# A change to a kernel

A Trainium2 kernel in raw Bass. Each change is traced through the code before it is run; then its result is given, and at the end why.

## The inputs

From the reference program:

~~~python
kernel_name = 'mk_adaln_d1_jaxref_r8_d071d9'
_drawn_inputs = setup_inputs
def setup_inputs(seed: int=0):
    np.random.seed(seed)
    _w = jnp.asarray
    def _L0_attn_setup():
        import jax, jax.numpy as jnp
        import numpy as np
        BLOCK_H = 32
        BLOCK_W = 32
        N_FEAT = 512
        K_FEAT = 512
        key = jax.random.key(seed)
        k1, k2, k3 = jax.random.split(key, 3)
        data = jax.random.normal(k1, (4, 128, K_FEAT), dtype=jnp.float32)
        weight = jax.random.normal(k2, (N_FEAT, K_FEAT), dtype=jnp.float32) * 0.02
        nb, kb = (N_FEAT // BLOCK_H, K_FEAT // BLOCK_W)
        block_pattern = jax.random.randint(k3, (nb, kb), 0, 2, dtype=jnp.int32)
        mask = jnp.repeat(jnp.repeat(block_pattern, BLOCK_H, axis=0), BLOCK_W, axis=1)
        return {'data': data, 'weight': weight, 'mask': mask}
    _L0_attn_in = _L0_attn_setup()
    def _L0_ffn_setup():
        import jax, jax.numpy as jnp
        import numpy as np
        HIDDEN = 512
        INTER = 1376
        SPARSITY = 0.5
        def _ternary_weight(key, out_dim, in_dim, sparsity):
            k_mask, k_sign = jax.random.split(key)
            nonzero = jax.random.bernoulli(k_mask, 1.0 - sparsity, (out_dim, in_dim))
            sign = jnp.where(jax.random.bernoulli(k_sign, 0.5, (out_dim, in_dim)), 1.0, -1.0)
            return (nonzero * sign).astype(jnp.float32)
        key = jax.random.key(seed)
        kx, kg, ku, kd, ksg, ksu, ksd = jax.random.split(key, 7)
        x = jax.random.normal(kx, (4, 256, HIDDEN), dtype=jnp.float32)
        Wg = _ternary_weight(kg, INTER, HIDDEN, SPARSITY)
        Wu = _ternary_weight(ku, INTER, HIDDEN, SPARSITY)
        Wd = _ternary_weight(kd, HIDDEN, INTER, SPARSITY)
        ag = jax.random.uniform(ksg, (INTER,), dtype=jnp.float32, minval=0.5, maxval=1.5) / np.sqrt(HIDDEN)
        au = jax.random.uniform(ksu, (INTER,), dtype=jnp.float32, minval=0.5, maxval=1.5) / np.sqrt(HIDDEN)
        ad = jax.random.uniform(ksd, (HIDDEN,), dtype=jnp.float32, minval=0.5, maxval=1.5) / np.sqrt(INTER)
        return {'x': x, 'Wg': Wg, 'Wu': Wu, 'Wd': Wd, 'ag': ag, 'au': au, 'ad': ad}
    _L0_ffn_in = _L0_ffn_setup()
    _L0_c = _w((lambda *s: np.random.randn(*s).astype(np.float32) * 0.05)(2, 512))
    _L0_wmod = _w((lambda *s: np.random.randn(*s).astype(np.float32) * 0.05)(512, 6 * 512) * 512 ** (-0.5))
    _d = {'L0_attn_data': _L0_attn_in['data'], 'L0_attn_weight': _L0_attn_in['weight'], 'L0_attn_mask': _L0_attn_in['mask'], 'L0_ffn_Wg': _L0_ffn_in['Wg'], 'L0_ffn_Wu': _L0_ffn_in['Wu'], 'L0_ffn_Wd': _L0_ffn_in['Wd'], 'L0_ffn_ag': _L0_ffn_in['ag'], 'L0_ffn_au': _L0_ffn_in['au'], 'L0_ffn_ad': _L0_ffn_in['ad'], 'L0_c': _L0_c, 'L0_wmod': _L0_wmod}
    _x0 = _d['L0_attn_data']
    _d['L0_attn_data'] = jax.random.normal(jax.random.fold_in(jax.random.key(seed), 1), (2, 512, 512), dtype=_x0.dtype)
    del _x0
    return _d
def setup_inputs(seed=0):
    import zlib
    import numpy as np
    out = dict(_drawn_inputs(seed))
    spreads = {}
    factors = {'L0_ffn_ag': 3.044, 'L0_ffn_au': 3.55, 'L0_ffn_ad': 3.581}
    for name, (base, spread) in spreads.items():
        noise = np.random.default_rng([zlib.crc32(name.encode()), seed]).standard_normal(out[name].shape)
        drawn = base * np.exp(spread * noise) if base else spread * noise
        out[name] = jnp.asarray(drawn.astype(out[name].dtype))
    for name, factor in factors.items():
        out[name] = (out[name] * factor).astype(out[name].dtype)
    return out
~~~

## The kernel

This version passes the check below. Parts that the changes do not touch are left out, as marked.

~~~python
from contextlib import ExitStack
import concourse.bass as bass
from concourse import mybir
F32 = mybir.dt.float32
F32R = mybir.dt.float32r
I32 = mybir.dt.int32
U16 = mybir.dt.uint16
U8 = mybir.dt.uint8
ALU = mybir.AluOpType
ACT = mybir.ActivationFunctionType
AX_X = mybir.AxisListType.X
AX_XY = mybir.AxisListType.XY
P = 128
D = 512
KT = D // P
NB = 2
TT = 4
SEQ = TT * P
F = 1376
C = -(-F // P)
FT = F - (C - 1) * P
BLK = 32
NBLK = D // BLK
EPS = 1e-5
GATE_MIN = 0.25
STEPS = NB * C
WARM_UP = 17
BY_POOL = TT
SETS = 4
SET_OF = [0, 1, 1, 2]
GATE_AT = 2 * KT
BLK_BANK = [7, 6, 7, 7]
MOST = 3 * KT
H1_CHUNK = C + -NB * KT * SEQ // (3 * D)
TURN_CHUNK = H1_CHUNK - 4
GRP = P // BLK
XN_FIRST = 2 * TT
MOVES = [(i, j) for i in range(P // BLK) for j in range(P // BLK) if i != j]
BY_SYNC = 7
LAG = 2
FIRST_ALONE = [0, 3]
HELD = 4
HALF = D // 2
SHIFT = BLK + NB
CHECKS_AT = {0: 1, 1: 1, 2: 1, 3: 1, 4: 1, 5: 1}
GROUPS = [(0, 4), (4, C - HELD), (C - HELD, C)]
GROUP_OF = [g for g, (a, b) in enumerate(GROUPS) for _ in range(a, b)]
def gu_bank(s, u):
    return 3 if (s, u) == (1, 1) else (2 * s + u + 2) % 3
def adaln_block(nc, x, att_w, att_mask, cond, mod_ln1, mod_ln2, mod_gate, w_gu, w_gu_tail, w_down,
                scales, scales_tail, down_scale, out):
    with ExitStack() as ctx:
        def sb(name, shape, dt=F32):
            return ctx.enter_context(nc.sbuf_tensor(name, shape, dt))
        def sem(name):
            return ctx.enter_context(nc.semaphore(name))
        xt = sb("xt", [P, NB * TT, D])
        xn = sb("xn", [P, TT, D])
        ht = sb("ht", [P, NB, KT, 2, SEQ], F32R)
        hbuf = sb("hbuf", [P, 2, SEQ])
        awork = sb("awork", [P, KT, D])
        maskt = sb("maskt", [P, KT, D], I32)
        in_split = sb("in_split", [P, 3, 2, D], F32R)
        modw = sb("modw", [P, 3, KT, D])
        rows = sb("rows", [P, 3, P])
        wffn = sb("wffn", [P, C, 3 * D])
        whi_gu = sb("whi_gu", [P, 2, 2 * D], F32R)
        whi_dn = sb("whi_dn", [P, 3, D], F32R)
        junk = sb("junk", [P, 3 * D], U8)
        scal = sb("scal", [P, C, 2])
        adc = sb("adc", [P, KT])
        gcol = sb("gcol", [P, 2, KT, NB])
        gscr = sb("gscr", [P, 2, KT, NB])
        gfin = sb("gfin", [P, 2, BLK])
        gturn = sb("gturn", [P, 2, BLK])
        gate_line = nc.dram_tensor("gate_line", (2, NB, KT, P), F32, kind="Internal").ap()
        condt = sb("condt", [P, KT, NB])
        sc = sb("sc", [P, KT, MOST * SHIFT])
        ident = sb("ident", [P, P])
        blkones = sb("blkones", [P, P])
        onerow = sb("onerow", [P, 1])
        onecol = sb("onecol", [P, 1])
        msum = sb("msum", [P, KT, NBLK])
        keep = sb("keep", [P, KT, NBLK])
        colv = sb("colv", [P, 2, KT, NB])
        modc = sb("modc", [P, 2, KT, 4])
        bns = sb("bns", [P, 2 * NB, TT, 6])
        mv = sb("mv", [P, 2 * NB, TT, 2])
        veps = sb("veps", [P, 2 * NB, TT])
        rstd = sb("rstd", [P, 2 * NB, TT])
        mhalf = sb("mhalf", [P, TT])
        chk = sb("chk", [P, C])
        flagv = sb("flagv", [P, len(GROUPS)], F32R)
        onecol_r = sb("onecol_r", [P, 2], F32R)
        flags = sb("flags", [1, len(GROUPS)], I32)
        gates = maskt[:, :, :].bitcast(F32)
        early = wffn[:, TURN_CHUNK:H1_CHUNK, :].rearrange("p c n -> p (c n)")
        xq0 = early[:, 0:TT * D].rearrange("p (j n) -> p j n", n=TT * P)
        xb0 = early[:, TT * D:2 * TT * D].rearrange("p (i n) -> p i n", n=D)
        xturn = early[:, 2 * TT * D:3 * TT * D].rearrange("p (k s) -> p k s", s=SEQ)
        xq = modw[:, 0, :, :].rearrange("p t (j k c) -> p t j k c", j=P // BLK, k=KT)
        xb = modw[:, 1, :, :].rearrange("p t (i k c) -> p t i k c", i=P // BLK, k=KT)
        h1 = wffn[:, H1_CHUNK:C, :].rearrange("p c n -> p (c n)")[:, 0:NB * KT * SEQ]\
            .rearrange("p (b k t) -> p b k t", b=NB, k=KT)
        silu_g = awork[:, 0:2, :]
        inner = awork[:, 2:4, :]
        def raw_gu(c, u, k):
            return wffn[:, c, (u * KT + k) * P:(u * KT + k + 1) * P]
        def raw_d(c):
            return wffn[:, c, 2 * D:3 * D]
        def whi_d(s):
            return ht[:, 0, 1, 0, :] if s == STEPS - 1 else whi_dn[:, s % 3, :]
        def inner_part(s, part):
            return ht[:, 0, 0, part, :] if s == STEPS - 1 else in_split[:, s % 3, part, :]
        bank = [ctx.enter_context(nc.psum_tensor(f"bank{i}", [P, D], F32)) for i in range(8)]
# ... lines 116 to 119 left out
        d_mask = [sem(f"d_mask{k}") for k in range(KT)]
        d_ln2 = [sem(f"d_ln2_{k}") for k in range(2)]
        d_gate = [sem(f"d_gate{k}") for k in range(2)]
        d_ffn = [sem(f"d_ffn{c}") for c in range(C)]
# ... lines 124 to 130 left out
        silu_c = sem("silu_c")
        rows_done = sem("rows_done")
        rows_copied = sem("rows_copied")
        cols_done = sem("cols_done")
# ... lines 135 to 168 left out
        flag_done = sem("flag_done")
        flag_ok = sem("flag_ok")
        ones_r_ok = sem("ones_r_ok")
# ... lines 172 to 175 left out
        silu_ok = sem("silu_ok")
        inner_ok = sem("inner_ok")
        in_hi = sem("in_hi")
        in_lo = sem("in_lo")
        down_mm = sem("down_mm")
        acc_mm = sem("acc_mm")
        acc_read = sem("acc_read")
        out_ok = sem("out_ok")
        out_last = sem("out_last")
        half_mm = sem("half_mm")
        half_read = sem("half_read")
        def wait_down(eng, s):
            if s % C == C - 1:
                eng.wait_ge(acc_mm, TT * (s // C + 1))
            else:
                eng.wait_ge(down_mm, s - s // C + 1)
        def move_first(eng, n):
            i, j = MOVES[n]
            eng.dma_start(xb0[BLK * j:BLK * (j + 1), i, :], xq0[BLK * i:BLK * (i + 1), j, :])\
               .then_inc(d_turn[j], 16)
        def store_gate(eng, layer):
            eng.wait_ge(gturn_ok, layer + 1)
            line = gate_line[layer].rearrange("b k i -> (b k) i")
            for g in range(GRP):
                eng.dma_start(line[:, g * BLK:(g + 1) * BLK], gturn[BLK * g:BLK * g + NB * KT, layer, :])\
                   .then_inc(d_line[layer], 16)
        block = ctx.enter_context(nc.Block())
        @block.sync
        def _(sp):
            for t in range(TT):
                sp.dma_start(xt[:, t, :], x[t * P:(t + 1) * P, :]).then_inc(d_x[t], 16)
            def load_mask(k):
                sp.dma_start(maskt[:, k, :], att_mask[k * P:(k + 1) * P, :]).then_inc(d_mask[k], 16)
            def load_ln1(k):
                sp.dma_start(modw[:, k // 2, 2 * (k % 2):2 * (k % 2) + 2, :], mod_ln1[k])\
                  .then_inc(d_ln1[k], 16)
            def load_att(k):
                sp.dma_start(awork[:, k, :], att_w[k * P:(k + 1) * P, :]).then_inc(d_att[k], 16)
            def load_x(t):
                sp.dma_start(xt[:, t, :], x[t * P:(t + 1) * P, :]).then_inc(d_x[t], 16)
            load_mask(0)
            load_ln1(0)
            load_att(0)
            load_ln1(1)
            load_ln1(2)
            load_mask(1)
            load_att(1)
            for t in range(TT, NB * TT):
                load_x(t)
            load_mask(2)
            load_att(2)
            load_ln1(3)
            sp.dma_start(modw[:, 2, :, :], mod_gate[0]).then_inc(d_gate[0], 16)
            load_mask(3)
            load_att(3)
            sp.wait_ge(rows_done, 2)
            sp.dma_start(modw[:, 0, :, :], mod_ln2[0]).then_inc(d_ln2[0], 16)
            sp.wait_ge(xn_ok, XN_FIRST + TT)
            for n in range(BY_SYNC):
                move_first(sp, n)
            sp.wait_ge(rows_done, 3)
            sp.dma_start(modw[:, 1, :, :], mod_ln2[1]).then_inc(d_ln2[1], 16)
            sp.dma_start(modw[:, 2, :, :], mod_gate[1]).then_inc(d_gate[1], 16)
            for c in range(C):
                if c == TURN_CHUNK:
                    sp.wait_ge(h_ok, 2 * TT)
                if c == H1_CHUNK:
                    sp.wait_ge(att_done, NB * TT)
                if c < C - 1:
                    sp.dma_start(wffn[:, c, 0:2 * D], w_gu[c]).then_inc(d_ffn[c], 16)
                    sp.dma_start(raw_d(c), w_down[c * P:(c + 1) * P, :]).then_inc(d_ffn[c], 16)
                else:
                    sp.wait_ge(tail_zero, 1)
                    sp.dma_start(wffn[:, c, 0:2 * D].rearrange("p (n i) -> p n i", i=P)[:, :, 0:FT],
                                 w_gu_tail).then_inc(d_ffn[c], 16)
                    sp.dma_start(wffn[0:FT, c, 2 * D:3 * D], w_down[c * P:F, :])\
                      .then_inc(d_ffn[c], 16)
            sp.wait_ge(xn_ok, XN_FIRST + 3 * TT)
            for j in range(P // BLK):
                for i in range(P // BLK):
                    sp.dma_start(modw[BLK * j:BLK * (j + 1), 1, :, i * P:(i + 1) * P],
                                 modw[BLK * i:BLK * (i + 1), 0, :, j * P:(j + 1) * P]).then_inc(d_blocks[j], 16)
            store_gate(sp, 1)
            sp.wait_ge(d_line[1], 16 * GRP)
            sp.wait_ge(msum_ok, KT)
            sp.dma_start(gates[:, NB:2 * NB, :].rearrange("p b n -> p (b n)"),
                         gate_line[1].rearrange("b k i -> (b k i)").partition_broadcast(P))\
              .then_inc(d_gates, 16)
            for n in range(BY_POOL):
                sp.wait_ge(out_ok, n + 1)
                sp.dma_start(out[n * P:(n + 1) * P, :], xt[:, n, :]).then_inc(d_out, 16)
            sp.wait_ge(d_out, 16 * (NB * TT + 1))
        @block.gpsimd
        def _(pool):
            pool.memset(ident[:, :], 0.0).then_inc(ident_z, 1)
            pool.memset(mhalf[:, :], -0.5).then_inc(ident_z, 1)
            pool.wait_ge(ident_z, 2)
            pool.affine_select(out=ident[:, :], in_=ident[:, :], compare_op=ALU.not_equal, fill=1.0,
                               base=0, pattern=[[-1, P]], channel_multiplier=1).then_inc(ident_ok, 1)
            def inverse_deviation(q, half):
                two = slice(2 * half, 2 * half + 2)
                pool.wait_ge(veps_ok, 2 * q + half + 1)
                pool.tensor_tensor(rstd[:, q, two], veps[:, q, two], mhalf[:, 0:2], ALU.pow)\
                    .then_inc(rstd_ok, 1)
            def mask_weights(k):
                pool.wait_ge(d_att[k], 16)
                pool.wait_ge(keep_ok, k + 1)
                w = awork[:, k, :].rearrange("p (b i) -> p b i", i=BLK)
                pool.tensor_tensor(w, w, keep[:, k, :].unsqueeze(2).to_broadcast([P, NBLK, BLK]),
                                   ALU.mult).then_inc(masked, 1)
            def add_to_x(b, t):
                n = b * TT + t
                pool.wait_ge(att_read, n + 1)
                pool.tensor_tensor(xt[:, n, :], xt[:, n, :], xn[:, t, :], ALU.add).then_inc(x1_ok, 1)
            inverse_deviation(0, 0)
# ... lines 291 to 310 left out
        def _(act):
# ... lines 312 to 318 left out
            act.activation(sc[:, :, :].rearrange("p j (i m) -> p j i m", m=SHIFT)[:, :, :, 0:NB],
                           condt[:, :, :].unsqueeze(2).to_broadcast([P, KT, MOST, NB]), ACT.Silu)\
               .then_inc(silu_c, 1)
            def copy_rows(n):
                act.wait_ge(rows_done, n + 1)
                if n == 0:
                    act.wait_ge(consts_ok, 6)
                if n == 3:
                    act.wait_ge(cols_done, 1)
                act.activation(rows[:, n % 3, :], bank[2 if n == 3 else 6][:, 0:P], ACT.Identity,
                               bias=onerow[:, 0:1]).then_inc(rows_copied, 1)
            def copy_gate(n, src):
                act.wait_ge(gate_done, n + 1)
                act.wait_ge(msum_ok, KT)
                act.activation(gates[:, n, :], src[:, :], ACT.Copy).then_inc(gate_ok, 1)
            def modulate(n):
                q, k = divmod(n, KT)
                layer, b = divmod(q, NB)
                act.wait_ge(xt_done, n + 1)
                act.wait_ge(modc_ok, SETS if layer else SET_OF[k] + 1)
                if q < 2:
                    dst = h1[:, b, k, :]
                else:
                    dst = hbuf[:, n % 2, :]
                    if n >= 10:
                        act.wait_ge(h_lo, n - 9)
                src = [bank[4 + n % 2][:, :], xturn[:, k, :], bank[n % 2][:, :], xn[:, k, :]][q]
                part = slice(0, SEQ)
                if n in FIRST_ALONE:
                    part = slice(P, SEQ)
                    act.activation(dst[:, 0:P], src[:, 0:P], ACT.Identity,
                                   bias=modc[:, layer, k, 2 + b:3 + b],
                                   scale=modc[:, layer, k, b:b + 1]).then_inc(h_first, 1)
                act.activation(dst[:, part], src[:, part], ACT.Identity,
                               bias=modc[:, layer, k, 2 + b:3 + b],
                               scale=modc[:, layer, k, b:b + 1]).then_inc(h_ok, 1)
            def check_chunk(c):
                act.wait_ge(d_ffn[c], 32)
                if c == C - 1:
                    act.wait_ge(tail_zero, 1)
                if c:
                    act.wait_ge(checked, c)
                low = wffn[:, c, :].bitcast(U16).rearrange("p (n h) -> p n h", h=2)[:, :, 0]
                act.activation(junk[:, :], low, ACT.Copy, accum_out=chk[:, c:c + 1])\
                   .then_inc(checked, 1)
            def round_gu(s):
                act.wait_ge(d_ffn[s % C], 32)
                if s >= 2:
                    act.wait_ge(up_mm, s - 1)
                act.activation(whi_gu[:, s % 2, :], wffn[:, s % C, 0:2 * D], ACT.Copy)\
                   .then_inc(wgu_hi, 1)
            def round_d(s):
                if s == STEPS - 1:
                    act.wait_ge(up_mm, C)
                elif s >= 3:
                    wait_down(act, s - 3)
                act.activation(whi_d(s), raw_d(s % C), ACT.Copy).then_inc(wd_hi, 1)
            check_at = iter(range(C))
            copy_rows(0)
            modulate(0)
            copy_rows(1)
            modulate(1)
            modulate(2)
            act.wait_ge(xn_ok, XN_FIRST + TT)
            move_first(act, BY_SYNC)
            move_first(act, BY_SYNC + 1)
            move_first(act, BY_SYNC + 2)
            move_first(act, BY_SYNC + 3)
            copy_rows(2)
            move_first(act, BY_SYNC + 4)
            modulate(3)
            copy_gate(0, bank[6])
            modulate(4)
            store_gate(act, 0)
            modulate(5)
            modulate(6)
            modulate(7)
            check_chunk(next(check_at))
            act.wait_ge(d_line[0], 16 * GRP)
            act.dma_start(gates[:, 1, :], gate_line[0, 1].rearrange("k i -> (k i)").partition_broadcast(P))\
               .then_inc(d_gate_first, 16)
            check_chunk(next(check_at))
            copy_rows(3)
            check_chunk(next(check_at))
            modulate(8)
            modulate(9)
            check_chunk(next(check_at))
            modulate(10)
            modulate(11)
            round_gu(0)
            check_chunk(next(check_at))
            for s in range(STEPS):
                if s + 1 < STEPS:
                    round_gu(s + 1)
                if s == 0:
                    for _ in range(CHECKS_AT[s]):
                        check_chunk(next(check_at))
                act.wait_ge(gate_mm, s + 1)
                if s == 0:
                    act.wait_ge(d_small, 48)
                if s >= 2:
                    act.wait_ge(inner_ok, s - 1)
                act.activation(silu_g[:, s % 2, :], bank[gu_bank(s, 0)][:, :], ACT.Silu,
                               scale=scal[:, s % C, 0:1]).then_inc(silu_ok, 1)
                round_d(s)
                if s > 0:
                    for _ in range(CHECKS_AT.get(s, 0)):
                        check_chunk(next(check_at))
                if 6 <= s < 10:
                    modulate(6 + s)
            for n in range(BY_POOL, NB * TT - 1):
                act.wait_ge(out_last, n - BY_POOL + 1)
                act.dma_start(out[n * P:(n + 1) * P, :], xt[:, n, :]).then_inc(d_out, 16)
            n = NB * TT - 1
            for i in range(2):
                cols = slice(i * HALF, (i + 1) * HALF)
                act.wait_ge(out_last, n - BY_POOL + 1 + i)
                act.dma_start(out[n * P:(n + 1) * P, cols], xt[:, n, cols]).then_inc(d_out, 16)
        @block.vector
        def _(dve):
            dve.memset(blkones[:, :], 0.0).then_inc(zeroed, 1)
            dve.memset(scal[:, C - 1, :], 0.0).then_inc(zeroed, 1)
            dve.memset(sc[:, :, :], 0.0).then_inc(zeroed, 1)
            dve.memset(gfin[:, :, :], 0.0).then_inc(zeroed, 1)
            dve.wait_ge(zeroed, 3)
            for g in range(P // BLK):
                s = slice(g * BLK, (g + 1) * BLK)
                dve.memset(blkones[s, s], 1.0).then_inc(consts_ok, 1)
            dve.memset(onecol[:, :], 1.0).then_inc(consts_ok, 1)
            scale_rows = ident[:, 0:2 * KT * NB].rearrange("p (k v b) -> p v b k", v=2, b=NB)[:, 0, :, :]
            dve.wait_ge(ident_ok, 1)
            dve.tensor_reduce(onerow[:, :], scale_rows, AX_XY, ALU.add).then_inc(consts_ok, 1)
            def stats(q, t):
                n = q * TT + t
                if q < 2:
                    dve.wait_ge(d_x[n], 16)
                else:
                    dve.wait_ge(x1_ok, n - NB * TT + 1)
                dve.bn_stats(bns[:, q, t, :], xt[:, n % (NB * TT), :]).then_inc(bn_done, 1)
                dve.wait_ge(bn_done, n + 1)
                dve.bn_aggr(mv[:, q, t, :], bns[:, q, t, :]).then_inc(stats_ok, 1)
                if t % 2:
                    dve.wait_ge(stats_ok, n + 1)
                    dve.tensor_scalar(veps[:, q, t - 1:t + 1], mv[:, q, t - 1:t + 1, 1], EPS, None, ALU.add)\
                       .then_inc(veps_ok, 1)
            def normalise_half(half, tiles):
                cols = slice(half * HALF, (half + 1) * HALF)
                for t in tiles:
                    if half == 0 and t % 2 == 0:
                        dve.wait_ge(rstd_ok, t // 2 + 1)
                        dve.wait_ge(stats_ok, t + 2)
                    dve.tensor_scalar(xn[:, t, cols], xt[:, t, cols], mv[:, 0, t, 0:1], rstd[:, 0, t:t + 1],
                                      ALU.subtract, ALU.mult).then_inc(xn_ok, 1)
            def normalise(q, tiles=range(TT)):
# ... lines 473 to 476 left out
                if q == 3:
                    dve.wait_ge(rows_done, SETS)
                for t in tiles:
                    if t % 2 == 0:
# ... lines 481 to 490 left out
            def keep_in_place(j):
                own = slice(BLK * j, BLK * (j + 1))
                dve.wait_ge(xn_ok, XN_FIRST + TT)
                dve.tensor_copy(xb0[own, j, :], xq0[own, j, :]).then_inc(kept_ok, 1)
            def transpose_first(k):
                if k == 0:
                    for j in range(GRP):
                        dve.wait_ge(d_turn[j], 16 * (GRP - 1))
                    dve.wait_ge(kept_ok, GRP)
                    dve.wait_ge(xt_done, TT)
                dve.transpose(xturn[:, k, :].rearrange("p (t i c) -> p i t c", t=TT, c=BLK),
                              xb0.rearrange("p i (t k c) -> p i t k c", t=TT, c=BLK)[:, :, :, k, :])\
                   .then_inc(xt_done, 1)
            def transpose_blocks(k):
                for j in range(P // BLK):
                    dve.wait_ge(d_blocks[j], 16 * (P // BLK))
                dve.wait_ge(xt_done, 3 * TT)
                dve.transpose(xn[:, k, :].rearrange("p (t i c) -> p t i c", t=TT, c=BLK), xb[:, :, :, k, :])\
                   .then_inc(xt_done, 1)
            def sum_mask(k):
                dve.wait_ge(d_mask[k], 16)
                dve.tensor_reduce(msum[:, k, :], maskt[:, k, :].rearrange("p (b i) -> p b i", i=BLK),
                                  AX_X, ALU.add).then_inc(msum_ok, 1)
            def keep_blocks(k):
                dve.wait_ge(blk_done, k + 1)
                dve.tensor_scalar(keep[:, k, :], bank[BLK_BANK[k]][:, 0:NBLK], 0.0, None, ALU.is_gt)\
                   .then_inc(keep_ok, 1)
            def sum_columns(use, src, first, count, dst):
                dve.wait_ge(cols_done, use + 1)
                part = src[:, 0:P].rearrange("p (j r) -> p r j", r=BLK)[:, first * NB:(first + count) * NB, :]
                return dve.tensor_reduce(dst, part, AX_X, ALU.add)
            def mod_columns(n):
                if n == SETS - 1:
                    dst = modc[:, 1, :, :]
                else:
                    dst = modc[:, 0, SET_OF.index(n):SET_OF.index(n) + SET_OF.count(n), :]
                sum_columns(n, bank[3 if n == SETS - 1 else 7], 0, 2 * dst.shape[1],
                            dst.rearrange("p k v -> p (k v)")).then_inc(modc_ok, 1)
            def gate_sums(layer):
                sum_columns(SETS - 2 + layer, bank[3 if layer else 7], GATE_AT, KT,
                            colv[:, layer, :, :].rearrange("p i b -> p (i b)")).then_inc(cols_ok, 1)
            def split(n):
                b, k = divmod(n - NB * KT, KT)
                i = n - NB * KT + 1
                dve.wait_ge(h_ok, n + 1)
                dve.tensor_copy(ht[:, b, k, 0, :], hbuf[:, n % 2, :]).then_inc(h_hi, 1)
                dve.wait_ge(h_hi, i)
                dve.tensor_tensor(ht[:, b, k, 1, :], hbuf[:, n % 2, :],
                                  ht[:, b, k, 0, :].bitcast(F32), ALU.subtract).then_inc(h_lo, 1)
# ... lines 540 to 562 left out
            def gate_linear(b, t):
                n = b * TT + t
                dve.wait_ge(att_done, n + 1)
                dve.wait_ge(xt_done, 3 * TT if b else TT)
                if b:
                    dve.wait_ge(d_gate_first, 16)
                    dve.wait_ge(x1_ok, TT)
                else:
                    dve.wait_ge(gate_ok, 1)
                dve.scalar_tensor_tensor(xn[:, t, :], bank[4 * b + t][:, :], 2.0, gates[:, b, :],
                                         ALU.mult, ALU.mult).then_inc(att_read, 1)
            def flag_vector(g):
                a, z = GROUPS[g]
                dve.wait_ge(checked, z)
                dve.tensor_reduce(flagv[:, g:g + 1], chk[:, a:z], AX_X, ALU.max)\
                   .then_inc(flagv_ok, 1)
            def read_flag(g):
                dve.wait_ge(flag_done, g + 1)
                dve.tensor_scalar(flags[0:1, g:g + 1], bank[3][0:1, 0:1], 0.0, None, ALU.is_gt)\
                   .then_inc(flag_ok, 1)
            def ffn_inner(s):
                c = s % C
                if s == 0:
                    dve.wait_ge(d_small, 48)
                dve.wait_ge(up_mm, s + 1)
                dve.wait_ge(silu_ok, s + 1)
                if s >= 2:
                    dve.wait_ge(in_lo, s - 1)
                dve.scalar_tensor_tensor(inner[:, s % 2, :], bank[gu_bank(s, 1)][:, :],
                                         scal[:, c, 1:2], silu_g[:, s % 2, :],
                                         ALU.mult, ALU.mult).then_inc(inner_ok, 1)
                dve.wait_ge(inner_ok, s + 1)
                if 3 <= s < STEPS - 1:
                    wait_down(dve, s - 3)
                hi, lo = inner_part(s, 0), inner_part(s, 1)
                dve.tensor_copy(hi, inner[:, s % 2, :]).then_inc(in_hi, 1)
                dve.wait_ge(in_hi, s + 1)
                dve.tensor_tensor(lo, inner[:, s % 2, :], hi.bitcast(F32), ALU.subtract)\
                   .then_inc(in_lo, 1)
            def gate_ffn(b, t):
                n = b * TT + t
                dve.wait_ge(acc_mm, n + 1)
                dve.wait_ge(d_gates, 16)
                dve.wait_ge(h_ok, 4 * TT)
                if b:
                    dve.wait_ge(out_ok, TT)
                dve.scalar_tensor_tensor(xn[:, t, :], bank[4 + t][:, :], 2.0, gates[:, 2 + b, :],
                                         ALU.mult, ALU.mult).then_inc(acc_read, 1)
            for t in range(TT):
                stats(0, t)
            sum_mask(0)
            normalise_half(0, range(TT))
            keep_blocks(0)
            mod_columns(0)
            normalise_half(1, range(TT))
            sum_mask(1)
            stats(1, 0)
            mod_columns(1)
            keep_blocks(1)
            stats(1, 1)
            stats(1, 2)
            sum_mask(2)
            stats(1, 3)
            keep_blocks(2)
            normalise(1)
            sum_mask(3)
            for j in range(GRP):
                keep_in_place(j)
            keep_blocks(3)
            mod_columns(2)
            gate_sums(0)
            guard_gate(0)
            transpose_first(0)
            for t in range(TT):
                gate_linear(0, t)
            transpose_first(1)
            transpose_first(2)
            transpose_first(3)
            for t in range(TT):
                stats(2, t)
            normalise(2)
            mod_columns(3)
            gate_sums(1)
            split(8)
            split(9)
            flag_vector(0)
            read_flag(0)
            split(10)
            split(11)
            dve.tensor_copy(onecol_r[:, :], onecol[:, 0:1].to_broadcast([P, 2])).then_inc(ones_r_ok, 1)
            for s in range(STEPS):
                if s == 0:
                    for t in range(TT):
                        gate_linear(1, t)
                for g, (first, _) in enumerate(GROUPS):
                    if s == first - 1:
                        flag_vector(g)
                        read_flag(g)
                ffn_inner(s)
                if s == 0:
                    stats(3, 0)
                    stats(3, 1)
                if s == 1:
                    stats(3, 2)
                    stats(3, 3)
                if s == 2:
                    normalise(3)
                if s == 3:
                    guard_gate(1)
                if 5 <= s < 9:
                    transpose_blocks(s - 5)
                if 6 <= s < 10:
                    split(6 + s)
                if s == C + LAG - 1:
                    for t in range(TT):
                        gate_ffn(0, t)
            for t in range(TT - 1):
                n = TT + t
                gate_ffn(1, t)
                dve.wait_ge(acc_read, n + 1)
                dve.tensor_tensor(xt[:, n, :], xt[:, n, :], xn[:, t, :], ALU.add)\
                   .then_inc(out_last, 1)
            n = NB * TT - 1
            for i, src in enumerate((bank[7], bank[3])):
                cols = slice(i * HALF, (i + 1) * HALF)
                dve.wait_ge(half_mm, i + 1)
                dve.scalar_tensor_tensor(xn[:, TT - 1, cols], src[:, cols], 2.0, gates[:, 3, cols],
                                         ALU.mult, ALU.mult).then_inc(half_read, 1)
                dve.wait_ge(half_read, i + 1)
                dve.tensor_tensor(xt[:, n, cols], xt[:, n, cols], xn[:, TT - 1, cols], ALU.add)\
                   .then_inc(out_last, 1)
        @block.tensor
        def _(pe):
            def mod_rows(blocks, dst):
                for i, (at, source) in enumerate(blocks):
                    for j in range(KT):
                        last = pe.matmul(dst[BLK * j:BLK * (j + 1), 0:P], sc[:, j, at * BLK:(at + 1) * BLK],
                                         source(j), start=(i == 0), stop=(i == len(blocks) - 1))
                last.then_inc(rows_done, 1)
            def ln1_block(k, v):
                m = modw[:, k // 2, 2 * (k % 2):2 * (k % 2) + 2, :].rearrange("p a n -> p (a n)")
                return lambda j: m[:, (2 * j + v) * P:(2 * j + v + 1) * P]
            def modw_block(slot, i):
                return lambda j: modw[:, slot, j, i * P:(i + 1) * P]
            def rows_first():
                pe.wait_ge(silu_c, 1)
                pe.wait_ge(d_ln1[0], 16)
                mod_rows([(v, ln1_block(0, v)) for v in range(2)], bank[6])
            def rows_second():
                pe.wait_ge(d_ln1[1], 16)
                pe.wait_ge(d_ln1[2], 16)
                pe.wait_ge(rows_copied, 1)
                mod_rows([(2 * k + v, ln1_block(k + 1, v)) for k in range(2) for v in range(2)], bank[6])
            def rows_third():
                pe.wait_ge(d_ln1[3], 16)
                pe.wait_ge(d_gate[0], 16)
                pe.wait_ge(rows_copied, 2)
                pe.wait_ge(keep_ok, 2)
                mod_rows([(v, ln1_block(3, v)) for v in range(2)] +
                         [(GATE_AT + i, modw_block(2, i)) for i in range(KT)], bank[6])
            def rows_last():
                pe.wait_ge(d_ln2[0], 16)
                pe.wait_ge(d_ln2[1], 16)
                pe.wait_ge(d_gate[1], 16)
                pe.wait_ge(att_read, 3)
                mod_rows([(KT * slot + i, modw_block(slot, i)) for slot in range(3) for i in range(KT)], bank[2])
            def columns(n):
                pe.wait_ge(rows_copied, n + 1)
                if n == SETS - 1:
                    pe.wait_ge(att_read, 4)
                else:
                    pe.wait_ge(keep_ok, [1, 1, KT][n])
                    if n:
                        pe.wait_ge(modc_ok, n)
                dst = bank[3 if n == SETS - 1 else 7]
                pe.transpose(dst[:, 0:P], rows[:, n % 3, :], ident[:, :]).then_inc(cols_done, 1)
            def mask_blocks(k):
                pe.wait_ge(msum_ok, k + 1)
                pe.wait_ge(consts_ok, 6)
                if k == 1:
                    pe.wait_ge(rows_copied, 2)
                elif k:
                    pe.wait_ge(keep_ok, k)
                    pe.wait_ge(modc_ok, 2)
                pe.matmul(bank[BLK_BANK[k]][:, 0:NBLK], blkones[:, :], msum[:, k, :], start=True, stop=True)\
                  .then_inc(blk_done, 1)
            def transposes(n, tiles=range(TT)):
                q, k = divmod(n, KT)
                dst = bank[4 + n % 2] if q == 0 else bank[n % 2]
                if k == 0:
                    pe.wait_ge(xn_ok, XN_FIRST + TT * q if q else TT)
                if n == 2:
                    pe.wait_ge(xn_ok, XN_FIRST)
                if q == 2 and k < 2:
                    pe.wait_ge(att_read, k + 1)
                elif n >= 2:
                    pe.wait_ge(h_ok, n - 1)
                for t in tiles:
                    last = pe.transpose(dst[:, t * P:(t + 1) * P], xn[:, t, k * P:(k + 1) * P],
                                        ident[:, :])
                if TT - 1 in tiles:
                    last.then_inc(xt_done, 1)
            def linear(b, k, t):
                alone = TT * b + k in FIRST_ALONE
                if t == 0 and alone:
                    pe.wait_ge(h_first, FIRST_ALONE.index(k) + 1)
                if t == (1 if alone else 0):
                    pe.wait_ge(h_ok, TT * b + k + 1)
                if t == 0:
                    if b == 0:
                        pe.wait_ge(masked, k + 1)
                if b == 1 and k == 0:
                    if t < 2:
                        pe.wait_ge(h_ok, 3 + t)
                    if t == 2:
                        pe.wait_ge(gate_ok, 1)
                last = pe.matmul(bank[4 * b + t][:, :], h1[:, b, k, t * P:(t + 1) * P],
                                 awork[:, k, :], start=(k == 0), stop=(k == KT - 1))
                if k == KT - 1:
                    last.then_inc(att_done, 1)
            def flag_sum(g):
                pe.wait_ge(flagv_ok, g + 1)
                if g == 0:
                    pe.matmul(bank[3][0:1, 0:1], flagv[:, 0:1].bitcast(F32), onecol[:, 0:1],
                              start=True, stop=True).then_inc(flag_done, 1)
                    return
                if g == 1:
                    pe.wait_ge(ones_r_ok, 1)
                pe.matmul(bank[3][0:1, 0:2], flagv[:, g:g + 1], onecol_r[:, :], start=True, stop=True)\
                  .then_inc(flag_done, 1)
            general = []
            def load_flag(g):
                pe.wait_ge(flag_ok, g + 1)
                general.append(pe.value_load(flags[0:1, g:g + 1], min_val=0, max_val=1))
            def gate_up_product(s, u, k, part, native):
                b, c = divmod(s, C)
                w = whi_gu[:, s % 2, (u * KT + k) * P:(u * KT + k + 1) * P]
                h = ht[:, b, k, part, :]
                if native:
                    w, h = raw_gu(c, u, k), h.bitcast(F32)
                return pe.matmul(bank[gu_bank(s, u)][:, :], w, h, start=(k == 0 and part == 0),
                                 stop=(k == KT - 1 and part == 1))
            def gate_up_first():
                pe.wait_ge(wgu_hi, 1)
                pe.wait_ge(modc_ok, SETS)
                pe.wait_ge(h_ok, 11)
                def products(native):
                    for k in range(KT):
                        for part in range(2):
                            pe.wait_ge(h_lo if part else h_hi, k + 1)
                            for u in range(2):
                                last = gate_up_product(0, u, k, part, native)
                                if k == KT - 1 and part == 1:
                                    last.then_inc(up_mm if u else gate_mm, 1)
                with pe.If(general[0]):
                    products(True)
                with pe.Else():
                    products(False)
            def gate_up(s):
                b, c = divmod(s, C)
                pe.wait_ge(wgu_hi, s + 1)
                def products(native):
                    for u, done in ((0, gate_mm), (1, up_mm)):
                        if u == 1 and s > 1:
                            pe.wait_ge(silu_ok, s)
                        for k in range(KT):
                            if c == 0 and u == 0:
                                pe.wait_ge(h_lo, TT * b + k + 1)
                            for part in range(2):
                                last = gate_up_product(s, u, k, part, native)
                        last.then_inc(done, 1)
                if s == 1:
                    pe.wait_ge(h_ok, 12)
                else:
                    pe.wait_ge(inner_ok, s - 1)
                with pe.If(general[GROUP_OF[c]]):
                    products(True)
                with pe.Else():
                    products(False)
            def down_half(s, i, native):
                c = s % C
                cols = slice(i * HALF, (i + 1) * HALF)
# ... lines 845 to 851 left out
                if c == C - 1:
                    last.then_inc(half_mm, 1)
                elif i == 1 and s < STEPS - HELD:
                    last.then_inc(down_mm, 1)
            def down_product(s, t, native):
# ... lines 857 to 878 left out
                def products(native):
                    for t in range(TT - b):
                        down_product(s, t, native)
                    if b == 1:
                        for i in range(2):
                            down_half(s, i, native)
# ... lines 885 to 888 left out
            def down_last():
                o, p, a, z = range(STEPS - HELD, STEPS)
                pe.wait_ge(in_lo, a + 1)
                pe.wait_ge(wd_hi, a + 1)
# ... lines 893 to 902 left out
                    for s in (o, p, a, z):
                        down_product(s, 2, native)
                    for i in range(2):
                        for s in (o, p, a, z):
                            down_half(s, i, native)
                with pe.If(general[-1]):
                    products(True)
                with pe.Else():
                    products(False)
            def gate_first():
                pe.wait_ge(gate_m, 1)
                for k in range(KT):
                    last = pe.transpose(bank[6][:, k * P:(k + 1) * P],
                                        gfin[:, 0, k:k + 1].to_broadcast([P, P]), ident[:, :])
                last.then_inc(gate_done, 1)
            pe.wait_ge(ident_ok, 1)
            for _ in range(WARM_UP):
                pe.matmul(bank[0][:, 0:P], ident[:, :], ident[:, :], start=True, stop=True)
            mask_blocks(0)
            rows_first()
            transposes(0, (0, 1))
            columns(0)
            transposes(0, (2, 3))
            transposes(1)
            between = {
                (0, 0): [rows_second],
                (0, 1): [lambda: columns(1), lambda: mask_blocks(1)],
                (0, 2): [lambda: transposes(2)],
                (1, 0): [lambda: mask_blocks(2)],
                (1, 1): [lambda: transposes(3)],
                (2, 1): [rows_third, lambda: mask_blocks(3)],
                (2, 2): [lambda: columns(2)],
                (3, 1): [gate_first],
            }
            for k in range(KT):
                for t in range(TT):
                    linear(0, k, t)
                    for more in between.get((k, t), []):
                        more()
            for k in range(KT):
                for t in range(TT):
                    linear(1, k, t)
                    if (k, t) == (1, 1):
                        rows_last()
                    if (k, t) == (1, 3):
                        columns(SETS - 1)
                    if (k, t) == (2, 0):
                        transposes(8)
                        transposes(9)
                    if (k, t) == (2, 2):
                        transposes(10)
                    if (k, t) == (2, 3):
                        transposes(11)
                        pe.wait_ge(modc_ok, SETS)
                        flag_sum(0)
                    if (k, t) == (3, 3):
                        load_flag(0)
            for s in range(STEPS):
                for g in range(1, len(GROUPS)):
                    if s == GROUPS[g][0]:
                        load_flag(g)
                if s == 0:
                    gate_up_first()
                else:
                    gate_up(s)
                for g in range(1, len(GROUPS)):
                    if s == GROUPS[g][0] - 1:
                        flag_sum(g)
                if LAG <= s < STEPS - HELD + LAG:
                    down(s - LAG)
            down_last()
def kernel(L0_attn_data, L0_attn_weight, L0_attn_mask, L0_ffn_Wg, L0_ffn_Wu, L0_ffn_Wd, L0_ffn_ag,
           L0_ffn_au, L0_ffn_ad, L0_c, L0_wmod):
    import numpy as np
    from concourse import bacc
    from concourse.bass_utils import run_bass_kernel_spmd
    def c_(a):
        return np.ascontiguousarray(a)
    x = np.asarray(L0_attn_data)
    shape = x.shape
    nf = C - 1
    wmod = np.asarray(L0_wmod).reshape(KT, P, 6, D)
    def ln_weights(scale, shift):
        w = wmod[:, :, [scale, shift], :].reshape(KT, P, 2, KT, P)
        return w.transpose(3, 1, 0, 2, 4)
    gu = np.stack([np.asarray(L0_ffn_Wg), np.asarray(L0_ffn_Wu)])
    gu_full = gu[:, :nf * P].reshape(2, nf, P, KT, P).transpose(1, 4, 0, 3, 2)
    gu_tail = gu[:, nf * P:].reshape(2, FT, KT, P).transpose(3, 0, 2, 1)
    sc = np.stack([np.asarray(L0_ffn_ag), np.asarray(L0_ffn_au)])
    ln2 = ln_weights(4, 3).reshape(2, 2, P, KT, 2 * P).transpose(0, 2, 3, 1, 4)
    arrays = {
        "x": c_(x.reshape(NB * SEQ, D)),
        "att_w": c_(np.asarray(L0_attn_weight).T),
        "att_mask": c_(np.asarray(L0_attn_mask).T),
        "cond": c_(np.asarray(L0_c).T.reshape(KT, P, NB).transpose(1, 0, 2)),
        "mod_ln1": c_(ln_weights(1, 0).reshape(KT, P, 2, D)),
        "mod_ln2": c_(ln2.reshape(2, P, KT, D)),
        "mod_gate": c_(wmod[:, :, [2, 5], :].transpose(2, 1, 0, 3)),
        "w_gu": c_(gu_full.reshape(nf, P, 2 * D)),
        "w_gu_tail": c_(gu_tail.reshape(P, 2 * KT, FT)),
        "w_down": c_(np.asarray(L0_ffn_Wd).T),
        "scales": c_(sc[:, :nf * P].reshape(2, nf, P).transpose(2, 1, 0)),
        "scales_tail": c_(sc[:, nf * P:].T),
        "down_scale": c_(np.asarray(L0_ffn_ad).reshape(KT, P).T),
    }
    nc = bacc.Bacc("TRN2", target_bir_lowering=False, num_devices=1)
    args = [nc.dram_tensor(f"in_{name}", a.shape, mybir.dt.from_np(a.dtype), kind="ExternalInput").ap()
            for name, a in arrays.items()]
    args.append(nc.dram_tensor("out_0", (NB * SEQ, D), F32, kind="ExternalOutput").ap())
# ... lines 1012 to 1015 left out
~~~

## The check

Each version is built for the chip and then run in the instruction-level simulator with its race detector on. The run must end, and the outputs must be finite and agree with the reference within bounds. A version can fail by a data race, a semaphore race, a deadlock, NaN or inf, wrong values, a read of memory that it has not written, or a refusal by the build. The simulator fills memory that was never written with NaN and refuses most reads of bytes that still belong to an earlier tile.

## Change 1, to the kernel above

~~~diff
--- before.py
+++ after.py
@@ -43,7 +43,8 @@
 HALF = D // 2
 SHIFT = BLK + NB
 CHECKS_AT = {0: 1, 1: 1, 2: 1, 3: 1, 4: 1, 5: 1}
-GROUPS = [(0, 4), (4, C - HELD), (C - HELD, C)]
+FLAG_VECTOR_AT = {1: 1, 6: 2}
+GROUPS = [(0, 3), (3, C - HELD), (C - HELD, C)]
 GROUP_OF = [g for g, (a, b) in enumerate(GROUPS) for _ in range(a, b)]
 def gu_bank(s, u):
     return 3 if (s, u) == (1, 1) else (2 * s + u + 2) % 3
@@ -228,12 +229,11 @@
             sp.dma_start(modw[:, 2, :, :], mod_gate[0]).then_inc(d_gate[0], 16)
             load_mask(3)
             load_att(3)
-            sp.wait_ge(rows_done, 2)
-            sp.dma_start(modw[:, 0, :, :], mod_ln2[0]).then_inc(d_ln2[0], 16)
             sp.wait_ge(xn_ok, XN_FIRST + TT)
             for n in range(BY_SYNC):
                 move_first(sp, n)
             sp.wait_ge(rows_done, 3)
+            sp.dma_start(modw[:, 0, :, :], mod_ln2[0]).then_inc(d_ln2[0], 16)
             sp.dma_start(modw[:, 1, :, :], mod_ln2[1]).then_inc(d_ln2[1], 16)
             sp.dma_start(modw[:, 2, :, :], mod_gate[1]).then_inc(d_gate[1], 16)
             for c in range(C):
@@ -393,12 +393,11 @@
             modulate(5)
             modulate(6)
             modulate(7)
-            check_chunk(next(check_at))
             act.wait_ge(d_line[0], 16 * GRP)
             act.dma_start(gates[:, 1, :], gate_line[0, 1].rearrange("k i -> (k i)").partition_broadcast(P))\
                .then_inc(d_gate_first, 16)
+            copy_rows(3)
             check_chunk(next(check_at))
-            copy_rows(3)
             check_chunk(next(check_at))
             modulate(8)
             modulate(9)
@@ -406,6 +405,7 @@
             modulate(10)
             modulate(11)
             round_gu(0)
+            check_chunk(next(check_at))
             check_chunk(next(check_at))
             for s in range(STEPS):
                 if s + 1 < STEPS:
@@ -646,19 +646,19 @@
             split(8)
             split(9)
             flag_vector(0)
+            split(10)
             read_flag(0)
-            split(10)
             split(11)
             dve.tensor_copy(onecol_r[:, :], onecol[:, 0:1].to_broadcast([P, 2])).then_inc(ones_r_ok, 1)
             for s in range(STEPS):
                 if s == 0:
                     for t in range(TT):
                         gate_linear(1, t)
-                for g, (first, _) in enumerate(GROUPS):
-                    if s == first - 1:
-                        flag_vector(g)
-                        read_flag(g)
+                if s in FLAG_VECTOR_AT:
+                    flag_vector(FLAG_VECTOR_AT[s])
                 ffn_inner(s)
+                if s in FLAG_VECTOR_AT:
+                    read_flag(FLAG_VECTOR_AT[s])
                 if s == 0:
                     stats(3, 0)
                     stats(3, 1)
@@ -953,6 +953,7 @@
                         transposes(10)
                     if (k, t) == (2, 3):
                         transposes(11)
+                    if (k, t) == (3, 1):
                         pe.wait_ge(modc_ok, SETS)
                         flag_sum(0)
                     if (k, t) == (3, 3):
~~~

### Trace

1. The diff, hunk by hunk.
 - Constants: `GROUPS` becomes [(0,3),(3,7),(7,11)], since C = 11 and HELD = 4. `FLAG_VECTOR_AT = {1: 1, 6: 2}` is new. `GROUP_OF` follows.
 - Sync queue: the `mod_ln2[0]` load into `modw` slot 0 moves after `xn_ok`, the block moves and `rows_done` 3. The wait for `rows_done` 2 goes.
 - ACT, first part: the check after `modulate(7)` goes, and `copy_rows(3)` precedes two checks. This touches `rows`, `chk`, `checked`.
 - ACT, second part: one more check after `round_gu(0)`.
 - DVE: `split(10)` now precedes `read_flag(0)`. In the step loop, `flag_vector(g)` runs before `ffn_inner(s)` and `read_flag(g)` after it, at s = 1 and s = 6. This touches `flagv`, `flags`, bank 3, `flagv_ok`, `flag_ok`.
 - PE: `flag_sum(0)` moves from linear (2,3) to (3,1) of batch 1. This touches bank 3 and `flag_done`.

2. Group indices. `GROUP_OF` gives chunks 0–2 group 0, 3–6 group 1, 7–10 group 2. On PE, `s == GROUPS[g][0]` loads flag 1 at s = 3 and flag 2 at s = 7, and `s == GROUPS[g][0] - 1` issues `flag_sum(1)` after `gate_up(2)` and `flag_sum(2)` after `gate_up(6)`. `general` has the required entry at every step: steps 0–2 use index 0, steps 3–6 index 1, steps 7–10 index 2. The second batch starts with all three.

3. Number of checks. Before the loop there are now 2 + 1 + 2 = 5. `CHECKS_AT` gives one each at s = 0..5, so 11 in all, which is C. `iter(range(C))` is therefore not exhausted early. `checked` reaches 3 after `modulate(9)`, 5 before the loop, 6 at s = 0, 7 at s = 1 and 11 at s = 5.

4. The moved `mod_ln2[0]` load. Can it overwrite weights still in use? Slot 0 holds ln1 blocks 0 and 1. `rows_first` and `rows_second` read those, and `rows_done` 3 is later than both. Does the reader still wait? `rows_last` has `pe.wait_ge(d_ln2[0], 16)`. Can the queue stall? `rows_third` needs `d_ln1[3]` and `d_gate[0]`, both issued earlier on the sync queue; `xn_ok` 12 comes from the first-batch and second-batch normalisation. Neither needs slot 0 reloaded. This place closes.

5. `copy_rows(3)` earlier on ACT. It waits for `rows_done` 4, raised by `rows_last` at linear (1,1) of batch 1. Those matmuls need `h_ok` up to 6, from modulates that precede it on ACT, and `att_read` 3, from `gate_linear(0, t)`, which needs `gate_ok` 1 from `copy_gate(0, ...)`, also earlier. There is no cycle. The rows slot is 3 % 3 = 0, and `act.wait_ge(cols_done, 1)` protects its earlier reader.

6. `flag_sum(0)` at (3,1). It waits for `flagv_ok` 1, hence `checked` 3, hence `modulate(8)` and `modulate(9)`, which need the transposes issued at (2,0). Those are earlier on PE. `read_flag(0)` now sits behind `split(10)`, which needs `h_ok` 11; `modulate(10)` needs `xt_done` 11 from `transposes(10)` at (2,2) and `h_lo` 1 from `split(8)`. `load_flag(0)` at (3,3) thus gets its value. Bank 3 at that moment: `gate_sums(1)` reads it earlier on the DVE queue than `flag_vector(0)`, whose increment PE waits on. The Trainium skill's PSUM page says the VectorE queue is strict FIFO, and that an update attached to an engine instruction fires on its completion. So the write follows that read.

7. Does the wait in `read_flag(1)` deadlock? DVE at s = 1 issues `flag_vector(1)` (`checked` 7), `ffn_inner(1)`, then `read_flag(1)` (`flag_done` 2). `checked` 7 comes from ACT at s = 1, after `silu` of step 1, which needs only `gate_mm` 2. `round_gu(2)` needs `up_mm` 1. PE `gate_up(2)` needs `wgu_hi` 3, `inner_ok` 1 and `silu_ok` 2, all available without `read_flag(1)`. `flag_sum(1)` then raises `flag_done` 2. No cycle.

8. Bank 3 at the new time of group 1. Banks by `gu_bank`: step 0 uses 2 and 0; step 1 uses 1 and, by `3 if (s, u) == (1, 1)`, bank 3; step 2 uses 0 and 1. So `gate_up(1)` leaves the up product of step 1 in all of bank 3, and `ffn_inner(1)` reads it with `bank[gu_bank(s, 1)][:, :]`, raising `inner_ok` to 2.
 `flag_sum(1)` writes `bank[3][0:1, 0:2]` with `start=True`. Is that write held until the read is over?

9. Waits of PE from `gate_up(1)` to that write, in order: `wgu_hi` 3, `pe.wait_ge(inner_ok, s - 1)` with s = 2, which is 1, `silu_ok` 2, then in `flag_sum(1)` `flagv_ok` 2 and `ones_r_ok` 1.
 - `inner_ok` 1 is the read in step 0, of bank 0.
 - `silu_ok` 2 is the ACT read of bank 1.
 - `wgu_hi` 3 rests on `up_mm` 1.
 - `flagv_ok` 2 is raised by `flag_vector(1)`, which DVE issues before `ffn_inner(1)`. It says nothing about a later instruction.
 - `ones_r_ok` is raised before the loop.
 The first wait for `inner_ok` 2 is in `gate_up(3)`, after `flag_sum(1)` on the same queue. `down(0)`, whose body is partly left out, is called after `flag_sum(1)` and cannot supply the order. `load_flag(1)` also comes later.

10. The reverse order is not enforced either: `ffn_inner(1)` waits for `up_mm` 2 and `silu_ok` 2, not for `flag_done`. So the DVE read of bank 3 and the TensorE write into it are unordered, on partition 0, columns 0 and 1, the same bytes. In the old version `flag_vector(1)` ran at s = 3, after `ffn_inner(1)` and `ffn_inner(2)` in the FIFO, so `flagv_ok` 2 covered the read; the new position removes that cover. The Trainium skill's PSUM page adds that a TensorE write and a VectorE read in one bank and quadrant at once raise a collision.

11. The other flag. At s = 6, `flag_sum(2)` follows `gate_up(6)`. The up bank there is (12+1+2) % 3 = 0, so `ffn_inner(6)` does not touch bank 3. The last reader of bank 3 is `read_flag(1)`, ordered through `load_flag(1)`. `checked` 11 is reached at s = 5. This one closes. `flags`, `flagv` and `onecol_r` keep their writers, and no operand shape changes beyond the `chk` slice widths of 3 and 4.

12. Weighing. The load move, the check count and the earlier `copy_rows(3)` hold, and no cycle appears. The unordered pair on bank 3 at step 1 follows from the waits on every schedule, even where the timing happens to give right numbers. If the write landed first, two up values would be spoiled, but the race itself should be reported first. The forecast is a data race between `flag_sum(1)` and `ffn_inner(1)`.

Verdict before the run: it fails with a data race (chance of passing: 4 in 100).

### Result

The version failed with a data race.

~~~text
PsumBankConflict: PSUM bank conflict (core 0): PE WRITE(bank3) and the earlier DVE READ(bank3) both use PSUM bank 3, partitions 0-31, and nothing orders them: the earlier instruction is DVE instruction #111 and engine PE is only synchronized with DVE instructions through #110.
Prior Instruction I-749 : DVE TensorScalarPtr wait:S[silu_ok]>=2 out=[dt.float32@awork_set+1536:[[2048, 128], [1, 512]]] in=[dt.float32@bank3_set:[[512, 128], [1, 512]], dt.float32@scal_set+3:[[22, 128], [1, 1]], dt.float32@awork_set+512:[[2048, 128], [1, 512]]] op0=AluOpType.mult reverse0=False op1=AluOpType.mult reverse1=False apply_transpose=False is_tensor_scalar_addr=False is_scalar_tensor_tensor=True is_tensor_tensor_scan=False negate_second_output=False  update:S[inner_ok]++1
Current Instruction I-1458 :  PE Matmult wait:S[ones_r_ok]>=1 out=[dt.float32@bank3_set:[[512, 1], [1, 2]]] in=[dt.float32r@onecol_r_set:[[2, 128], [1, 2]], dt.float32r@flagv_set+1:[[3, 128], [1, 1]]] start_tensor_calc=True stop_tensor_calc=True tile_size=(128, 32) tile_position=(0, 0)  update:S[flag_done]++1
~~~

## Trying a fix

Steps 8 to 10 found this fault: I-1458 is `flag_sum(1)`, I-749 is the bank 3 read in `ffn_inner(1)`, instruction #111, and `flagv_ok` covers only through #110. The repair must make the write wait for `inner_ok` 2; no other flag shares its bank with an up product.

~~~diff
--- before.py
+++ after.py
@@ -789,4 +789,5 @@
                 if g == 1:
                     pe.wait_ge(ones_r_ok, 1)
+                    pe.wait_ge(inner_ok, 2)
                 pe.matmul(bank[3][0:1, 0:2], flagv[:, g:g + 1], onecol_r[:, :], start=True, stop=True)\
                   .then_inc(flag_done, 1)
~~~

`inner_ok` 2 is raised by I-749 itself, so the write now follows the read. The new risk is a cycle: `ffn_inner(1)` needs `up_mm` 2 and `silu_ok` 2, both reachable before `flag_sum(1)`, and `read_flag(1)` comes after that increment on DVE. A later `inner_ok` increment follows the counted ones on the same queue. What remains is a second fault in left-out lines, which seems unlikely. Chance of passing: 92 in 100.

The patched version passed the check.

The run confirms that the added wait ends the reported conflict, with no cycle or further fault that the check meets; the patched version was not run on a chip. It cures the fault and gives up only the overlap of `flag_sum(1)`, and PE work queued behind it, with the read in `ffn_inner(1)`. By the order of the DVE queue, placing `flag_vector` after `ffn_inner(s)` would also serve, so the repair need not wait for `inner_ok` 2 itself; that placement was not run. "no other flag shares its bank with an up product" is false: every `flag_sum` writes bank 3; the others are ordered by other waits.

## Why change 1 failed

The deciding rule comes from the message: accesses by two engines to one PSUM bank and quadrant must be ordered. Before the change there was a second cover besides `flagv_ok`: `flag_sum(1)` followed `gate_up(3)`, which waits for `inner_ok` 2. The Trainium skill's PSUM page says that a colliding read mostly returns wrong data, so on a chip the values read can be wrong whenever the two overlap; not run.

The trace in hindsight. The forecast was right. Steps 8 and 9 decided it, and both hold: PE's waits before the flag write reach only `inner_ok` 1 and a `flagv_ok` raised one DVE instruction too early. Step 10 names just one of the two old covers; `gate_up(3)` stood before the old `flag_sum(1)` as well. Step 9 mentions the partly omitted `down(0)` but rests on call order, which is printed. The pass of the patched version shows no other fault met by the checker, in line with the closings in steps 4 to 7 and 11.

To carry over. When a signal, or the instruction that waits for it, is moved ahead of other instructions on its engine, and the waiting instruction overwrites memory that another engine reads, such as a PSUM bank, check which covers of the last reader came from the old positions, and which remaining wait reaches that reader.
